# A change to a kernel

A Trainium2 kernel in raw Bass. Each change is traced through the code before it is run; then its result is given, and at the end why.

## The inputs

From the reference program:

~~~python
kernel_name = 'mk_gnn_resnorm_d4_gnn_r8_8be140'
~~~

The reference program's inputs, by name, type and shape:

~~~text
x: float32 [6250, 128]
src: int32 [106250]
dst: int32 [106250]
edge_attr_32: float32 [106250, 32]
edge_attr_50: float32 [106250, 50]
edge_weight: float32 [106250]
L0_gnn_Wq: float32 [8, 128, 16]
L0_gnn_bq: float32 [8, 16]
L0_gnn_Wk: float32 [8, 128, 16]
L0_gnn_bk: float32 [8, 16]
L0_gnn_Wv: float32 [8, 128, 16]
L0_gnn_bv: float32 [8, 16]
L0_gnn_We: float32 [8, 16]
L0_gnn_Wskip: float32 [8, 128, 16]
L0_gnn_bskip: float32 [8, 16]
L0_gnn_Wo: float32 [128, 128]
L0_gnn_bo: float32 [128]
L0_gnn_gamma: float32 [128]
L0_gnn_beta: float32 [128]
L1_gnn_W1: float32 [128, 288]
L1_gnn_b1: float32 [128]
L1_gnn_W2: float32 [128, 128]
L1_gnn_b2: float32 [128]
L1_gnn_Wu: float32 [128, 128]
L1_gnn_bu: float32 [128]
L1_gnn_gamma: float32 [128]
L1_gnn_beta: float32 [128]
L2_gnn_mlp_w0: float32 [128, 50]
L2_gnn_mlp_b0: float32 [128]
L2_gnn_mlp_w2: float32 [128, 128]
L2_gnn_mlp_b2: float32 [128]
L2_gnn_lin1_w: float32 [128, 128]
L2_gnn_lin2_w: float32 [128, 128]
L2_gnn_lin2_b: float32 [128]
L2_gnn_lin_w: float32 [128, 128]
L2_gnn_lin_b: float32 [128]
L3_gnn_W_in: float32 [128, 128]
L3_gnn_b_in: float32 [128]
L3_gnn_W_out: float32 [128, 128]
L3_gnn_b_out: float32 [128]
L3_gnn_w_ih: float32 [384, 256]
L3_gnn_w_hh: float32 [384, 128]
L3_gnn_b_ih: float32 [384]
L3_gnn_b_hh: float32 [384]
~~~

## The kernel

This version passes the check below. Parts that the changes do not touch are left out, as marked.

~~~python
from contextlib import ExitStack
import concourse.bass as bass
from concourse import mybir
F32 = mybir.dt.float32
I32 = mybir.dt.int32
BF16 = mybir.dt.bfloat16
ALU = mybir.AluOpType
ACT = mybir.ActivationFunctionType
AX_X = mybir.AxisListType.X
PE_ENGINE = mybir.EngineType.PE
DVE_ENGINE = mybir.EngineType.DVE
SP_ENGINE = mybir.EngineType.SP
P = 128
N = 6250
E = 106250
F = 128
H = 8
D = F // H
A1, A2 = 32, 50
NB = -(-N // P)
NT = NB + 1
U = 4
R = 4
TILES = -(-(E // P + NB) // (U * R)) * U * R
BATCHES = TILES // U
SLOTS = TILES * P
CHUNK = -(-(E + P) // P)
EP = CHUNK * P
NOWHERE = 1 << 20
SU = 8
JC = -(-TILES // P)
SQ = 8
SP_PARTS = TILES // SQ
SL = SQ * P
# ... lines 35 to 41 stand in the diff
B1_0 = ACC_N
B1_N = 2 * H * SL - ACC_N
B2_0 = B1_0 + B1_N
B2_N = TILES * H
ARENA = B2_0 + B2_N
def at_least(eng, sem, value, tick):
    if isinstance(value, int):
        if value > 0:
            eng.wait_ge(sem, value)
        return
    eng.wait_ge(sem, value)
    eng.sem_inc(tick, 1)
def rounds(eng, count, ring, step, peeled=1):
    for k in range(peeled * ring):
        step(k, k // ring, k % ring)
    with eng.Fori(peeled, count // ring) as i:
        for r in range(ring):
            step(i * ring + r, i, r)
class Core:
    def __init__(self, nc):
        self.nc, self.used, self.w = nc, [], {}
    def semaphore(self, name):
# ... lines 64 to 69 left out
def arena(c, start, shape, dtype=F32):
# ... lines 71 to 82 left out
def wide(ap, n):
    return ap.unsqueeze(2).broadcast_to([ap.shape[0], ap.shape[1], n])
def over(ap, n):
    return ap.unsqueeze(1).broadcast_to([ap.shape[0], n, ap.shape[1]])
def stage_setup(nc, c, t):
    with ExitStack() as ctx:
        sem = lambda n: c.semaphore(n)
        loaded, base, ready, cleared = sem("su_loaded"), sem("su_base"), sem("su_ready"), sem("su_cleared")
        filled, ints, copied = sem("su_filled"), sem("su_ints"), sem("su_copied")
# ... lines 92 to 97 left out
        block = ctx.enter_context(nc.Block())
# ... lines 99 to 109 left out
        def _(pool):
            pool.iota(jint[:, :], [[1, TILES]], base=0, channel_multiplier=0).then_inc(ints, 1)
            pool.iota(pint[:, :], [[0, 8]], base=0, channel_multiplier=1).then_inc(ints, 1)
            pool.memset(c.ones[:, :], 1.0).then_inc(base, 1)
            pool.memset(c.ident[:, :], 0.0).then_inc(base, 1)
            pool.wait_ge(base, 2)
            pool.affine_select(out=c.ident[:, :], in_=c.ident[:, :], compare_op=ALU.not_equal, fill=1.0,
                               base=0, pattern=[[-1, P]], channel_multiplier=1).then_inc(base, 1)
            pool.affine_select(out=c.before[:, :], in_=c.ones[:, :], compare_op=ALU.is_gt, fill=0.0,
                               base=0, pattern=[[1, P]], channel_multiplier=-1).then_inc(base, 1)
            pool.affine_select(out=c.previous[:, :], in_=c.ones[:, :], compare_op=ALU.is_equal, fill=0.0,
                               base=1, pattern=[[-1, P]], channel_multiplier=1).then_inc(base, 1)
            pool.wait_ge(base, 5)
            pool.memset(fill[:, :], float(NOWHERE)).then_inc(filled, 1)
        @block.scalar
        def _(act):
            act.wait_ge(loaded, 16 * (len(loads) + 3))
            act.activation(c.src_f[:, :], c.src_i, ACT.Copy).then_inc(copied, 1)
            act.activation(c.dst_f[:, :], c.dst_i, ACT.Copy).then_inc(copied, 1)
        @block.vector
        def _(dve):
            dve.memset(c.x[:, N // P:NT, :], 0.0).then_inc(cleared, 1)
            dve.wait_ge(ints, 2)
            dve.tensor_copy(c.j[:, :], jint[:, :]).then_inc(ready, 1)
            dve.tensor_copy(c.part[:, :], pint[:, 0:1]).then_inc(ready, 1)
            dve.wait_ge(ready, 2)
            dve.tensor_scalar(c.bounds[:, :], c.j[:, 0:NB], float(P), float(P), ALU.mult, ALU.add).then_inc(ready, 1)
def stage_lists(nc, c, t):
    with ExitStack() as ctx:
        sem = lambda n: c.semaphore(n)
        sb = lambda n, s, d: ctx.enter_context(nc.sbuf_tensor(n, s, d))
# ... lines 141 to 147 stand in the diff
        whole = {s: sb(f"li_whole_{s}", [P, 1], I32) for s in "ds"}
        inside, past, wider = arena(c, B1_0, [TILES]), arena(c, B1_0 + TILES, [TILES]), sb("li_wider", [P, P], F32)
# ... lines 150 to 155 stand in the diff
        mask, mask2 = arena(c, B2_0 + TILES, [TILES]), arena(c, B2_0 + 2 * TILES, [TILES])
        half = TILES // 2
        ps = pb("li_ps", [P, 512], F32)
        psw = pb("li_psw", [P, 2, 512], F32)
        psb = pb("li_psb", [P, 2, 512], F32)
        psf = pb("li_psf", [P, 2, 512], F32)
        flat = {"src": t["src"], "dst": t["dst"], "w": t["edge_weight"]}
        block = ctx.enter_context(nc.Block())
        V = {}
        M = {name: n + 1 for n, name in enumerate([
            "dends", "dstarts", "dfirst", "cols", "dbucket", "sends", "sstarts", "sfirst", "sbucket", "base",
            "turnedsrc", "turneddst", "turnedw"])}
        @block.vector
        def _(dve):
            n = [0]
            def done(ins, name=None):
                n[0] += 1
                ins.then_inc(v, 1)
                if name:
                    V[name] = n[0]
                dve.wait_ge(v, n[0])
            def counts(side, key):
                def one(b):
                    return dve.tensor_scalar(junk[:, :], key[:, :], c.bounds[:, bass.ds(b, 1)], 0.0, ALU.is_lt,
                                             ALU.add, accum_out=count[side][:, bass.ds(b, 1)])
                base = 0 if side == "d" else NB
                if base:
                    dve.wait_ge(counted, base)
                one(0).then_inc(counted, 1)
                with dve.Fori(1, NB) as b:
                    at_least(dve, counted, b + base, tick)
                    one(b).then_inc(counted, 1)
                dve.wait_ge(counted, base + NB)
            def tiles_of(side):
                s = small[side][0:NB, :]
                dve.wait_ge(m, M[side + "ends"])
                done(dve.tensor_copy(s[:, 0:1], ps[0:NB, 0:1]), side + "ends")
                dve.wait_ge(m, M[side + "starts"])
# ... lines 194 to 199 left out
                dve.wait_ge(m, M[side + "first"])
                done(dve.tensor_copy(s[:, 4:5], ps[0:NB, 2:3]))
                done(dve.tensor_tensor(s[:, 5:6], s[:, 4:5], s[:, 3:4], ALU.add))
                done(dve.scalar_tensor_tensor(out=s[:, 6:7], in0=s[:, 4:5], scalar=-float(P), in1=s[:, 1:2],
                                              op0=ALU.mult, op1=ALU.add))
                done(dve.tensor_scalar(past[0:NB, :], c.j[0:NB, :], s[:, 5:6], None, ALU.is_ge), side + "past")
            counts("d", c.dst_f)
            tiles_of("d")
            s = small["d"][0:NB, :]
            done(dve.tensor_scalar(inside[0:NB, :], c.j[0:NB, :], s[:, 4:5], None, ALU.is_ge))
# ... lines 210 to 215 stand in the diff
                done(dve.tensor_scalar(cols_f[0:q, k:k + 1], c.part[0:q, :], float(P), float(k * P * P), ALU.mult, ALU.add))
# ... lines 217 to 222 stand in the diff
                                              op0=ALU.mult, op1=ALU.add))
                done(dve.tensor_copy(bucket_f[:, at], psb[:, h, 0:half]))
            done(dve.tensor_scalar(c.edge0, mask[32:33, :], float(E - 1), None, ALU.min))
            done(dve.tensor_copy(c.bucket_d, bucket_f[0:1, :]), "dused")
            counts("s", c.src_f)
            tiles_of("s")
            dve.wait_ge(m, M["sbucket"])
            for h in range(2):
                at = slice(h * half, (h + 1) * half)
                done(dve.tensor_scalar(c.window_s[:, at], psb[:, h, 0:half], float(P), None, ALU.mult))
                done(dve.tensor_copy(c.bucket_s[:, at], psb[64:65, h, 0:half]))
            done(dve.tensor_scalar(slot0[:, :], c.ident[0:NB, 0:NB], small["s"][0:NB, 4:5], float(P), ALU.mult, ALU.mult))
            done(dve.tensor_copy(own[:, :], count["s"][:, :]))
            done(dve.tensor_tensor(own[:, 1:NB], count["s"][:, 1:NB], count["s"][:, 0:NB - 1], ALU.subtract), "own")
            dve.wait_ge(m, M["base"])
            done(dve.tensor_scalar(c.base[:, :], ps[:, 64:64 + NB], -1.0, None, ALU.add))
# ... lines 239 to 244 stand in the diff
                    got = psf[:, h, 0:b - a]
                    if name == "src":
                        ins = dve.tensor_scalar(c.gather_d[:, a:b], got, float(N - 1), None, ALU.min)
                    elif name == "dst":
                        ins = dve.scalar_tensor_tensor(out=c.local_d[:, a:b], in0=bucket_f[:, a:b], scalar=-float(P), in1=got,
                                                       op0=ALU.mult, op1=ALU.add)
                    else:
                        ins = dve.tensor_copy(c.weight[:, a:b], got)
# ... lines 253 to 264 left out
            dve.wait_ge(sined, 1)
            done(dve.tensor_tensor(mask, mask2, mask2, ALU.mult))
            done(dve.tensor_scalar(c.cutoff[:, :], mask, -1.0, 1.0, ALU.mult, ALU.add))
        @block.gpsimd
        def _(pool):
            pool.wait_ge(v, V["columns"])
            for f, name in enumerate(["src", "dst", "w"]):
                table = flat[name].rearrange("(e one) -> e one", one=1)
                for k in range(JC):
# ... lines 274 to 279 stand in the diff
                act.wait_ge(gathered[f], 16 * JC)
                act.activation(fields[:, f, :, :], fields_i[:, f, :, :], ACT.Copy).then_inc(floats, 1)
            act.wait_ge(v, V["sine_arg"])
            act.activation(mask2, mask, ACT.Sin, scale=3.141592653589793).then_inc(sined, 1)
        @block.tensor
        def _(pe):
            n = [0]
# ... lines 287 to 290 left out
            for side in "ds":
                s = small[side]
                pe.wait_ge(counted, NB if side == "d" else 2 * NB)
                if side == "s":
                    pe.wait_ge(v, V["dused"])
                mark(pe.matmul(ps[0:NB, 0:1], count[side][:, :], c.ones[:, 0:1], start=True, stop=True), side + "ends")
                pe.wait_ge(v, V[side + "ends"])
                mark(pe.matmul(ps[0:NB, 1:2], c.previous[0:NB, 0:NB], s[0:NB, 0:1], start=True, stop=True), side + "starts")
                pe.wait_ge(v, V[side + "tiles"])
                mark(pe.matmul(ps[0:NB, 2:3], c.before[0:NB, 0:NB], s[0:NB, 3:4], start=True, stop=True), side + "first")
                if side == "d":
                    pe.wait_ge(v, V["wider"])
                    for k in range(JC):
                        q = min(P, TILES - k * P)
                        ins = pe.matmul(ps[0:q, 8 + k:9 + k], inside[0:NB, k * P:k * P + q], s[0:NB, 6:7], start=True, stop=True)
                    mark(ins, "cols")
                    for h in range(2):
                        pe.matmul(psw[:, h, 0:half], wider[0:NB, :], inside[0:NB, h * half:(h + 1) * half], start=True, stop=True)
# ... lines 309 to 314 stand in the diff
            mark(pe.matmul(ps[:, 64:64 + NB], c.ones[0:NB, :], slot0[:, :], start=False, stop=True), "base")
            for f, name in enumerate(["src", "dst", "w"]):
                if f < 2:
                    pe.wait_ge(floats, f + 1)
                else:
                    pe.wait_ge(gathered[2], 16 * JC)
                if f:
                    pe.wait_ge(v, V[f"took{['src', 'dst', 'w'][f - 1]}1"])
# ... lines 323 to 326 left out
def sweep(nc, c, name, sources, products, vector=None, scalar=None, store=None):
    with ExitStack() as ctx:
        sem = lambda n: c.semaphore(name + n)
        turned, copied, multiplied, tick = sem("_turned"), sem("_copied"), sem("_multiplied"), sem("_tick")
        staged = sem("_staged")
        fixed = ctx.enter_context(nc.sbuf_tensor(name + "_fixed", [P, 2, len(sources), P], F32))
        vec, sca = sem("_vector"), sem("_scalar")
        stored = [sem(f"_stored{q}") for q in range(2)]
        xt = ctx.enter_context(nc.sbuf_tensor(name + "_xt", [P, 2, len(sources), P], F32))
        ring = ctx.enter_context(nc.sbuf_tensor(name + "_ring", [P, 2, 384], F32)) if store else None
        pt = ctx.enter_context(nc.psum_tensor(name + "_pt", [P, 2, 512], F32))
# ... lines 338 to 340 left out
        block = ctx.enter_context(nc.Block())
        @block.gpsimd
        def _(pool):
            def step(k, i, q):
                at_least(pool, turned, k - 1, tick)
                for s, (src, m) in enumerate(sources):
                    pool.tensor_copy(fixed[:, q, s, 0:m], src(k)).then_inc(staged, 1)
            rounds(pool, NT, 2, step)
        @block.tensor
        def _(pe):
            def turn(k, q):
                at_least(pe, staged, n_src * (k + 1), tick)
                at_least(pe, copied, n_src * (k - 1), tick)
                for s, (src, m) in enumerate(sources):
                    ins = pe.transpose(pt[0:m, q, s * P:(s + 1) * P], fixed[:, q, s, 0:m], c.ident[:, :])
                ins.then_inc(turned, 1)
# ... lines 357 to 367 left out
            def step(k, i, q):
                turn(k, q)
                if not isinstance(k, int) or k > 0:
                    multiply(k - 1, 1 - q)
# ... lines 372 to 374 left out
        def _(act):
            def copy(k, q):
                at_least(act, turned, k + 1, tick)
                at_least(act, multiplied, k - 1, tick)
                for s, (src, m) in enumerate(sources):
                    act.activation(xt[0:m, q, s, :], pt[0:m, q, s * P:(s + 1) * P], ACT.Copy).then_inc(copied, 1)
# ... lines 381 to 387 left out
            def step(k, i, q):
                copy(k, q)
                if scalar and (not isinstance(k, int) or k > 0):
                    evacuate(k - 1, i if q else i - 1, 1 - q)
# ... lines 392 to 396 left out
            def _(dve):
                def step(k, i, q):
                    at_least(dve, multiplied, k + 1, tick)
                    vector(dve, k, po[:, q, :]).then_inc(vec, 1)
                rounds(dve, NT, 2, step)
# ... lines 402 to 404 left out
                def step(k, i, q):
                    at_least(sp, sca, k + 1, tick)
                    for dram, a, b in store(k):
                        sp.dma_start(dram, ring[:, q, a:b]).then_inc(stored[q], 16)
# ... lines 409 to 413 left out
        done = c.semaphore(name + "_done")
        block = ctx.enter_context(nc.Block())
# ... lines 416 to 422 left out
        def _(dve):
            run(dve, "v")
        @block.scalar
        def _(act):
            run(act, "s")
def norm_steps(c, y, squares, small, gamma=None, beta=None, residual=None, out=None):
    s, r = small[:, 0, :], small[:, 1, :]
    steps = [
# ... lines 431 to 454 left out
def gather_rows(pool, c, table, index, ring, index_ready, arrived, freed, tick):
    def step(k, i, r):
        at_least(pool, index_ready, k + 1, tick)
        for sem, per in freed:
            if isinstance(sem, list):
                at_least(pool, sem[r], per * i, tick)
            else:
                at_least(pool, sem, per * (k - R + 1), tick)
        for u in range(U):
            pool.indirect_dma_start(ring[:, r, u, :], None, table, bass.IndirectOffsetOnAxis(index[:, r, u:u + 1], 0))\
                .then_inc(arrived[r], 16)
    rounds(pool, BATCHES, R, step)
def take_index(act, source, index, k, i, r, arrived, index_ready, tick):
    at_least(act, arrived[r], i * 16 * U, tick)
    act.activation(index[:, r, :], source[:, bass.ds(k * U, U)], ACT.Copy).then_inc(index_ready, 1)
def is_first(k):
    return isinstance(k, int) and k == 0
def loaded_values(nc, row, k, engine, top):
# ... lines 473 to 478 stand in the diff
        at_least(dve, added, k * U + u, tick)
        to = acc[:, bass.ds(which[u], 1), 0:width].rearrange("p one f -> p (one f)")
        dve.tensor_tensor(to, to, psum[:, u, 0:width], ALU.add).then_inc(added, 1)
def stage_attention_scores(nc, c):
    with ExitStack() as ctx:
# ... lines 484 to 496 stand in the diff
            gather_rows(pool, c, c.kv, index, ring, index_ready, arrived, [(producted, 1), (kept, 16)], tick)
# ... lines 498 to 551 stand in the diff
                at_least(dve, reduced, k - 1, tick)
# ... lines 553 to 588 stand in the diff
        v, m, s = (c.semaphore("mx_" + n) for n in ("v", "m", "s"))
        sb = lambda n, shape: ctx.enter_context(nc.sbuf_tensor("mx_" + n, shape, F32))
        a = arena(c, ACC0, [H, SL])[0:SP_PARTS, :, :]
        b = arena(c, ACC0 + H * SL, [H, SL])[0:SP_PARTS, :, :]
        pen, keys = sb("pen", [P, SL + 2]), sb("keys", [P, SL])
        ends, carry = sb("ends", [P, 4, H]), sb("carry", [P, 2, H])
        row = sb("row", [H, 10, P])
        pt = ctx.enter_context(nc.psum_tensor("mx_pt", [P, 4, 512], F32))
        Q = SP_PARTS
        pieces = [(h, g) for h in range(H) for g in range(SQ // 4)]
        block = ctx.enter_context(nc.Block())
        V, M, S = {}, {}, {}
# ... lines 601 to 608 left out
        def _(dve):
            n = [0]
            def done(ins, name=None):
                n[0] += 1
                ins.then_inc(v, 1)
                if name:
                    V[name] = n[0]
                dve.wait_ge(v, n[0])
            dve.wait_ge(s, S[f"keys{SQ // 4 - 1}"])
# ... lines 618 to 711 left out
        def _(act):
            for n, name in enumerate(takes):
                act.wait_ge(m, M[name])
                src = pt[0:Q, n % 4, :]
                if name.startswith("keys"):
                    g = int(name[4:])
                    to = keys[0:Q, g * 512:(g + 1) * 512]
                else:
                    h, g = int(name[2]), int(name[3])
                    to = a[:, h, g * 512:(g + 1) * 512]
# ... lines 722 to 724 left out
def stage_attention_sums(nc, c):
    with ExitStack() as ctx:
        sem = lambda n: c.semaphore("as_" + n)
        sb = lambda n, s, d: ctx.enter_context(nc.sbuf_tensor("as_" + n, s, d))
        acc = arena(c, ACC0, [NT, C_END])
        ring = sb("ring", [P, R, U, F], F32)
        hot, msg = sb("hot", [P, 2, U, P], F32), sb("msg", [P, 2, U, C_END], F32)
        slot, rec = sb("slot", [P, R, SU], I32), sb("rec", [P, R, SU, 2], F32)
        pa = ctx.enter_context(nc.psum_tensor("as_pa", [P, 2, U, 256], F32))
        arrived, scattered = [sem(f"arrived{r}") for r in range(R)], [sem(f"scattered{r}") for r in range(R)]
        hots, made, summed, added, packed, start, tick = (sem(n) for n in ("hots", "made", "summed", "added", "packed", "start", "tick"))
        block = ctx.enter_context(nc.Block())
        S_BATCHES = CHUNK // SU
        @block.gpsimd
        def _(pool):
            def step(k, i, r):
                at_least(pool, packed, 3 * (k + 1), tick)
                for u in range(SU):
                    pool.indirect_dma_start(c.records, bass.IndirectOffsetOnAxis(slot[:, r, u:u + 1], 0), rec[:, r, u, :], None,
                                            bounds_check=SLOTS - 1, oob_is_err=False).then_inc(scattered[r], 16)
            rounds(pool, S_BATCHES, R, step)
            for r in range(R):
                pool.wait_ge(scattered[r], 16 * SU * S_BATCHES // R)
        @block.scalar
        def _(act):
            def step(k, i, r):
                at_least(act, scattered[r], 16 * SU * i, tick)
                act.activation(slot[:, r, :], c.slot_of[:, bass.ds(k * SU, SU)], ACT.Copy).then_inc(packed, 1)
                act.activation(rec[:, r, :, 0], c.dst_f[:, bass.ds(k * SU, SU)], ACT.Copy).then_inc(packed, 1)
                act.activation(rec[:, r, :, 1], c.src_f[:, bass.ds(k * SU, SU)], ACT.Copy).then_inc(packed, 1)
            rounds(act, S_BATCHES, R, step)
        @block.sync
        def _(sp):
            def step(k, i, r):
                at_least(sp, made, 4 * (k - R + 1), tick)
                sp.dma_start(ring[:, r, :, :].rearrange("p u f -> p (u f)"), c.values[bass.ds(k, 1), :, :, :].rearrange("one p u f -> p (one u f)"))\
                    .then_inc(arrived[r], 16)
            rounds(sp, BATCHES, R, step)
        @block.tensor
        def _(pe):
            def step(k, i, r):
# ... lines 766 to 772 left out
                ins.then_inc(summed, 1)
            rounds(pe, BATCHES, R, step)
        @block.vector
        def _(dve):
            dve.memset(acc, 0.0).then_inc(start, 1)
            dve.memset(msg[:, :, :, C_CNT:C_END], 1.0).then_inc(start, 1)
            dve.wait_ge(start, 2)
            def make(k, i, r):
# ... lines 781 to 803 stand in the diff
        sem = lambda n: c.semaphore(name + n)
        sb = lambda n, s, d=F32: ctx.enter_context(nc.sbuf_tensor(name + n, s, d))
        pb = lambda n, s: ctx.enter_context(nc.psum_tensor(name + n, s, F32))
        index, ring = sb("index", [P, R, U], I32), sb("ring", [P, R, U, F])
        hot = sb("hot", [P, R, U, P])
        width_a = F + 1 if layer is None else F
        pa = pb("pa", [P, 2, U, 256 if layer is None else F])
        arrived, attributes = [sem(f"arrived{r}") for r in range(R)], [sem(f"attributes{r}") for r in range(R)]
        index_ready, hots, summed, added, start, tick = (sem(n) for n in ("index", "hots", "summed", "added", "start", "tick"))
        turned, copied, first, second, third, sent, ready = (sem(n) for n in ("turned", "copied", "first", "second", "third", "sent", "ready"))
        if layer:
            width = A1 if layer == 1 else A2
            attr = sb("attr", [width, R, U * P])
            msg = sb("msg", [P, 2, U, P])
            tmp = sb("tmp", [P, 2, U, P])
            ph = pb("ph", [P, 2, U, F])
            pt = pb("pt", [P, 2, U, P])
        if layer == 1:
            hot_t = sb("hot_t", [P, 2, U, P], BF16)
# ... lines 823 to 827 left out
        block = ctx.enter_context(nc.Block())
        @block.gpsimd
        def _(pool):
            gather_rows(pool, c, table, index, ring, index_ready, arrived, [(freed, 1)], tick)
# ... lines 832 to 834 left out
                def step(k, i, r):
                    e0 = loaded_values(nc, c.edge0, k, SP_ENGINE, E - 1)
                    at_least(sp, ready, k - R + 1, tick)
                    for u in range(U):
                        sp.dma_start(attr[:, r, u * P:(u + 1) * P], attr_dram[:, bass.ds(e0[u], P)]).then_inc(attributes[r], 16)
                rounds(sp, BATCHES, R, step)
        @block.scalar
        def _(act):
# ... lines 843 to 863 left out
            def step(k, i, r):
                take_index(act, gather, index, k, i, r, arrived, index_ready, tick)
                if layer and not is_first(k):
                    work(k - 1, i if r else i - 1, (r - 1) % R)
                if layer == 1 and not (isinstance(k, int) and k < 2):
                    relu(k - 2, i if r > 1 else i - 1, (r - 2) % R)
            rounds(act, BATCHES, R, step)
            last = BATCHES - 1
# ... lines 872 to 877 left out
        def _(pe):
            def turn(k, i, r):
# ... lines 880 to 890 left out
            def hidden(k, i, r):
                q = r % 2
                if layer == 1:
                    which = loaded_values(nc, buckets, k, PE_ENGINE, NT - 1)
# ... lines 895 to 972 left out
            def add(k, i, r):
                at_least(dve, summed, k + 1, tick)
                add_to_buckets(nc, dve, acc, buckets, pa[:, r % 2, :, :], width_a, k, added, tick)
# ... lines 976 to 1014 left out
def load_weights(nc, c, ctx, t, name, natural=(), rows=(), wide_rows=()):
    loaded = c.semaphore(name + "_weights")
    loads = []
    for group, how in ((natural, 0), (rows, 0), (wide_rows, 1)):
        for attr, src in group:
            src = t[src] if isinstance(src, str) else src
            tile = ctx.enter_context(nc.sbuf_tensor(name + "_" + attr, [P, src.shape[1]] if how else list(src.shape), F32))
# ... lines 1022 to 1024 left out
        block = inner.enter_context(nc.Block())
        @block.sync
        def _(sp):
            for to, src in loads:
                sp.dma_start(to, src).then_inc(loaded, 16)
            sp.wait_ge(loaded, 16 * len(loads))
# ... lines 1031 to 1041 left out
        c.alpha = arena(c, B2_0, [TILES, H])
        c.query_parts = [arena(c, n * NT * QW // 2, [NT, QW], BF16) for n in range(3)]
        def keep(k):
            return [(tile_rows(c.kv3, k), 0, 2 * F), (tile_rows(c.skip, k), 2 * F, 3 * F)]
# ... lines 1046 to 1057 left out
        acc, heads, y = arena(c, ACC0, [NT, C_END]), arena(c, B1_0, [NT, F]), arena(c, B2_0, [NT, F])
# ... lines 1059 to 1075 left out
def load_whole(nc, c, to, table, name):
    with ExitStack() as ctx:
        loaded = c.semaphore(name + "_loaded")
        block = ctx.enter_context(nc.Block())
        @block.sync
        def _(sp):
            sp.dma_start(to, table.rearrange("t p f -> p t f")).then_inc(loaded, 16)
            sp.wait_ge(loaded, 16)
def edge_mlp_layer(nc, c, t, small):
    with ExitStack() as ctx:
        load_weights(nc, c, ctx, t, "l1", natural=[(n, "L1_" + n) for n in ("w1s", "w1d", "w1e", "w2", "b2_col", "wu")],
                     rows=[("b1", "L1_b1"), ("bu", "L1_bu")], wide_rows=[("gamma", "L1_gamma"), ("beta", "L1_beta")])
        acc, full, mid, y = arena(c, ACC0, [NT, F]), arena(c, ACC0, [NT, F]), arena(c, B1_0, [NT, F]), arena(c, B2_0, [NT, F])
# ... lines 1089 to 1098 left out
        with ExitStack() as inner:
            made = c.semaphore("l1_made")
            took = c.semaphore("l1_took")
# ... lines 1102 to 1104 left out
            def _(pe):
                pe.matmul(pw[:, 0:F], c.w["w2"][:, :], c.w["wu"][:, :], start=True, stop=True).then_inc(made, 1)
                pe.matmul(pw[:, F:2 * F], c.w["b2_col"][:, 0:1].broadcast_to([P, P]), c.w["wu"][:, :], start=True, stop=True).then_inc(made, 1)
            @block.vector
            def _(dve):
                dve.wait_ge(made, 2)
                dve.tensor_copy(w_both[:, :], pw[:, 0:F]).then_inc(took, 1)
                dve.tensor_copy(b_both[:, :], pw[:, F:2 * F]).then_inc(took, 1)
# ... lines 1113 to 1124 left out
        acc, h1, z = arena(c, ACC0, [NT, F]), arena(c, B1_0, [NT, F]), arena(c, B2_0, [NT, F])
# ... lines 1126 to 1145 left out
        sem = lambda n: c.semaphore("re_" + n)
        loaded, stored, turned, took = sem("loaded"), sem("stored"), sem("turned"), sem("took")
        rec = arena(c, ACC0, [JC, 2 * P])
        ps = ctx.enter_context(nc.psum_tensor("re_ps", [P, 2, 2, 512], F32))
        full = TILES // P
        rest = TILES - full * P
        slots = c.records.rearrange("(j p) two -> j (p two)", p=P)
        block = ctx.enter_context(nc.Block())
        @block.sync
        def _(sp):
            sp.dma_start(c.table3.rearrange("t p f -> p t f"), c.x[:, :, :]).then_inc(stored, 16)
            sp.dma_start(rec[:, 0:full, :], slots[0:full * P, :].rearrange("(k j) f -> j k f", j=P)).then_inc(loaded, 16)
            sp.dma_start(rec[0:rest, full, :], slots[full * P:TILES, :]).then_inc(loaded, 16)
            sp.wait_ge(stored, 16)
# ... lines 1160 to 1168 left out
        def _(dve):
            dve.wait_ge(turned, 1)
            for h, (a, b) in enumerate(((0, 512), (512, TILES))):
                dve.tensor_scalar(gather_s[:, a:b], ps[:, 0, h, 0:b - a], float(N - 1), None, ALU.min).then_inc(took, 1)
                dve.tensor_tensor(local_s[:, a:b], ps[:, 1, h, 0:b - a], c.window_s[:, a:b], ALU.subtract).then_inc(took, 1)
def gated_layer(nc, c, t, small, out):
    with ExitStack() as ctx:
# ... lines 1176 to 1188 left out
        with ExitStack() as inner:
            made = c.semaphore("l3_made")
            took = c.semaphore("l3_took")
# ... lines 1192 to 1194 left out
            def _(pe):
                pe.matmul(pw[:, 0, 0:3 * F], c.w["w_in"][:, :], c.w["wih1"][:, :], start=True, stop=True).then_inc(made, 1)
                pe.matmul(pw[:, 1, 0:3 * F], c.w["w_out"][:, :], c.w["wih2"][:, :], start=True, stop=True).then_inc(made, 1)
                pe.matmul(pw[0:1, 2, 0:3 * F], c.w["b_in_col"][:, :], c.w["wih1"][:, :], start=True, stop=True).then_inc(made, 1)
                pe.matmul(pw[0:1, 3, 0:3 * F], c.w["b_out_col"][:, :], c.w["wih2"][:, :], start=True, stop=True).then_inc(made, 1)
# ... lines 1200 to 1202 left out
                def done(ins):
                    n[0] += 1
                    ins.then_inc(took, 1)
                    dve.wait_ge(took, n[0])
# ... lines 1207 to 1225 left out
        with ExitStack() as last:
            stored = c.semaphore("stored")
# ... lines 1228 to 1230 left out
            def _(sp):
                sp.dma_start(out[0:whole, :].rearrange("(t p) f -> p t f", p=P), y[:, 0:N // P, :]).then_inc(stored, 16)
                sp.dma_start(out[whole:N, :], y[0:N - whole, N // P, :]).then_inc(stored, 16)
                sp.wait_ge(stored, 32)
def stage_gates(nc, c, fwd, rev, seen, p_in, p_out, bias, y):
    with ExitStack() as ctx:
        sem = lambda n: c.semaphore("ga_" + n)
        turned, copied, multiplied, squashed, vec, tick = (sem(n) for n in ("turned", "copied", "multiplied", "squashed", "vec", "tick"))
# ... lines 1239 to 1241 left out
        new = ctx.enter_context(nc.sbuf_tensor("ga_new", [P, 2, F], F32))
        pt = ctx.enter_context(nc.psum_tensor("ga_pt", [P, 2, 512], F32))
        ps = ctx.enter_context(nc.psum_tensor("ga_ps", [P, 2, 512], F32))
# ... lines 1245 to 1249 left out
        block = ctx.enter_context(nc.Block())
        @block.gpsimd
        def _(pool):
            def step(k, i, q):
                at_least(pool, turned, k - 1, tick)
                for n, src in enumerate((at_tile(fwd, k, 0, F), at_tile(rev, k, 0, F), at_tile(c.x, k))):
                    pool.tensor_copy(fixed[:, q, n, :], src).then_inc(staged, 1)
                pool.tensor_copy(flags[:, q, :], at_tile(seen, k)).then_inc(staged, 1)
            rounds(pool, NT, 2, step)
        @block.tensor
        def _(pe):
            def turn(k, q):
# ... lines 1262 to 1279 left out
            def step(k, i, q):
                turn(k, q)
                if not is_first(k):
                    multiply(k - 1, 1 - q)
# ... lines 1284 to 1286 left out
        def _(act):
            def copy(k, q):
# ... lines 1289 to 1291 left out
                for n in range(2):
                    act.activation(st[:, q, n, :], ps[0:1, q, n * P:(n + 1) * P], ACT.Copy).then_inc(copied, 1)
# ... lines 1294 to 1299 left out
            def step(k, i, q):
                copy(k, q)
                if not is_first(k):
                    squash(k - 1, 1 - q)
# ... lines 1304 to 1306 left out
        def _(dve):
            def step(k, i, q):
                n, x, to = new[:, q, :], at_tile(c.x, k), at_tile(y, k)
# ... lines 1310 to 1315 left out
                dve.tensor_tensor(to, x, n, ALU.subtract).then_inc(vec, 1)
                at_least(dve, vec, VEC * k + 3, tick)
                dve.tensor_tensor(to, to, z, ALU.mult).then_inc(vec, 1)
                at_least(dve, vec, VEC * k + 4, tick)
                dve.tensor_tensor(to, to, n, ALU.add).then_inc(vec, 1)
            rounds(dve, NT, 2, step)
            dve.wait_ge(vec, VEC * NT)
            dve.tensor_tensor(y, y, c.x[:, :, :], ALU.add).then_inc(vec, 1)
def gnn_kernel(nc, t, out):
    c = Core(nc)
    scratch = lambda name, shape: nc.dram_tensor(name, shape, F32, kind="Internal").ap()
# ... lines 1327 to 1332 stand in the diff
    c.table = c.table3.rearrange("t p f -> (t p) f")
    c.attr1, c.attr2 = t["edge_attr_32"], t["edge_attr_50"]
    with ExitStack() as ctx:
        sb = lambda ctx, name, shape, dt=F32: ctx.enter_context(nc.sbuf_tensor(name, shape, dt))
        c.arena = sb(ctx, "arena", [P, ARENA])
        c.x = sb(ctx, "nodes", [P, NT, F])
        c.ident, c.ones = sb(ctx, "ident", [P, P]), sb(ctx, "ones", [P, P])
        c.j, c.part, c.bounds = sb(ctx, "j", [P, TILES]), sb(ctx, "part", [P, 1]), sb(ctx, "bounds", [P, NB])
        c.gather_d, c.local_d, c.weight, c.cutoff = (sb(ctx, n, [P, TILES]) for n in ("gather_d", "local_d", "weight", "cutoff"))
# ... lines 1342 to 1345 left out
        c.bucket_d, c.edge0, c.bucket_s = ints[0:1, :], ints[32:33, :], ints[64:65, :]
# ... lines 1347 to 1349 left out
            c.base = sb(early, "base", [P, NB])
            with ExitStack() as first:
                c.before, c.previous = sb(first, "before", [P, P]), sb(first, "previous", [P, P])
# ... lines 1353 to 1362 left out
def kernel(**inputs):
# ... lines 1364 to 1370 left out
    at = {
# ... lines 1372 to 1400 left out
~~~

## The check

Each version is built for the chip and then run in the instruction-level simulator with its race detector on. The run must end, and the outputs must be finite and agree with the reference within bounds. A version can fail by a data race, a semaphore race, a deadlock, NaN or inf, wrong values, a read of memory that it has not written, or a refusal by the build. The simulator fills memory that was never written with NaN and refuses most reads of bytes that still belong to an earlier tile.

## Change 1, to the kernel above

~~~diff
--- before.py
+++ after.py
@@ -35,7 +35,7 @@
 FAR = -1.0e30
 LN_EPS = 1e-5
 LOG2 = 0.6931471805599453
-assert CHUNK % SU == 0 and (CHUNK // SU) % R == 0 and TILES % SQ == 0 and NB <= BATCHES // R - 1
+assert R == 4 and CHUNK % SU == 0 and (CHUNK // SU) % R == 0 and TILES % SQ == 0 and NB <= BATCHES // R - 1
 C_EX, C_EW, C_CNT, C_END = F, F + H, F + 2 * H, F + 2 * H + 1
 QW = F + H
 ACC0, ACC_N = 0, NT * C_END + 6
@@ -141,7 +141,7 @@
         pb = lambda n, s, d: ctx.enter_context(nc.psum_tensor(n, s, d))
         counted, tick, v, m = sem("li_counted"), sem("li_tick"), sem("li_v"), sem("li_m")
         gathered, floats, turned = [sem(f"li_gathered{i}") for i in range(3)], sem("li_floats"), sem("li_turned")
-        sined = sem("li_sined")
+        sined, stored = sem("li_sined"), sem("li_stored")
         junk = sb("li_junk", [P, CHUNK], F32)
         count = {s: sb(f"li_count_{s}", [P, NB], F32) for s in "ds"}
         small = {s: sb(f"li_small_{s}", [P, 8], F32) for s in "ds"}
@@ -150,6 +150,8 @@
         slot0 = sb("li_slot0", [NB, NB], F32)
         own = sb("li_own", [P, NB], F32)
         cols_f, cols_i = sb("li_cols_f", [P, 8], F32), sb("li_cols_i", [P, 8], I32)
+        bucket_c = sb("li_bucket_c", [P, 8], F32)
+        rows_bf = arena(c, ACC0 + 4 * 1024, [JC, P], BF16)
         fields_i = arena(c, ACC0, [2, JC, P], I32)
         fields = arena(c, B1_0 + 2 * TILES, [3, JC, P])
         bucket_f = arena(c, B2_0, [TILES])
@@ -210,6 +212,7 @@
             done(dve.tensor_tensor(inside[0:NB, :], inside[0:NB, :], past[0:NB, :], ALU.subtract))
             done(dve.tensor_scalar(wider[0:NB, :], c.ones[0:NB, :], s[:, 6:7], None, ALU.mult), "wider")
             done(dve.memset(cols_f[:, :], 0.0))
+            done(dve.memset(bucket_c[:, :], 0.0))
             dve.wait_ge(m, M["cols"])
             for k in range(JC):
                 q = min(P, TILES - k * P)
@@ -217,6 +220,9 @@
                 done(dve.tensor_tensor(cols_f[0:q, k:k + 1], cols_f[0:q, k:k + 1], ps[0:q, 8 + k:9 + k], ALU.add))
             done(dve.tensor_scalar(cols_i[:, :], cols_f[:, :], float(E - 1), None, ALU.min), "columns")
             dve.wait_ge(m, M["dbucket"])
+            for k in range(JC):
+                q = min(P, TILES - k * P)
+                done(dve.tensor_scalar(bucket_c[0:q, k:k + 1], ps[0:q, 16 + k:17 + k], -float(P), None, ALU.mult))
             for h in range(2):
                 at = slice(h * half, (h + 1) * half)
                 done(dve.scalar_tensor_tensor(out=mask[32:33, at], in0=c.j[32:33, at], scalar=float(P), in1=psw[32:33, h, 0:half],
@@ -239,6 +245,10 @@
             done(dve.tensor_scalar(c.src_i, c.src_i, 7, None, ALU.arith_shift_right))
             done(dve.tensor_copy(c.src_bucket[:, :], c.src_i))
             done(dve.tensor_scalar(c.slot_of[:, :], c.src_bucket[:, :], float(NB), float(4 * SLOTS), ALU.is_ge, ALU.mult))
+            dve.wait_ge(floats, 2)
+            for k in range(JC):
+                q = min(P, TILES - k * P)
+                done(dve.tensor_scalar(rows_bf[0:q, k, :], fields[0:q, 1, k, :], bucket_c[0:q, k:k + 1], None, ALU.add), "rows")
             for f, name in enumerate(["src", "dst", "w"]):
                 dve.wait_ge(m, M["turned" + name])
                 for h, (a, b) in enumerate(((0, 512), (512, TILES))):
@@ -274,6 +284,13 @@
                     to = fields[:, 2, k, :] if name == "w" else fields_i[:, f, k, :]
                     pool.indirect_dma_start(to, None, table, bass.IndirectOffsetOnAxis(cols_i[:, k:k + 1], 0))\
                         .then_inc(gathered[f], 16)
+        @block.sync
+        def _(sp):
+            sp.wait_ge(v, V["rows"])
+            full, rest = TILES // P, TILES % P
+            sp.dma_start(c.local_rows[0:full * P, :].rearrange("(k j) f -> j k f", j=P), rows_bf[:, 0:full, :]).then_inc(stored, 16)
+            sp.dma_start(c.local_rows[full * P:TILES, :], rows_bf[0:rest, full, :]).then_inc(stored, 16)
+            sp.wait_ge(stored, 32)
         @block.scalar
         def _(act):
             for f in range(2):
@@ -309,6 +326,10 @@
                 pe.wait_ge(v, V[side + "past"])
                 for h in range(2):
                     ins = pe.matmul(psb[:, h, 0:half], c.ones[0:NB, :], past[0:NB, h * half:(h + 1) * half], start=True, stop=True)
+                if side == "d":
+                    for k in range(JC):
+                        q = min(P, TILES - k * P)
+                        ins = pe.matmul(ps[0:q, 16 + k:17 + k], past[0:NB, k * P:k * P + q], c.ones[0:NB, 0:1], start=True, stop=True)
                 mark(ins, side + "bucket")
             pe.wait_ge(v, V["own"])
             pe.matmul(ps[:, 64:64 + NB], c.before[:, :], own[:, :], start=True, stop=False)
@@ -473,6 +494,24 @@
     return nc.values_load_multi_w_load_instructions(
         row[:, bass.ds(k * U, U)], engines=(engine,), min_val=0, max_val=top,
         skip_runtime_bounds_check_because="the vector engine made them within these bounds")[1]
+class Adds:
+    def __init__(self, nc, dve, acc, buckets, psum, width, k, summed, added, tick):
+        self.which = loaded_values(nc, buckets, k, DVE_ENGINE, NT - 1)
+        self.dve, self.acc, self.psum, self.width, self.k, self.added, self.tick = dve, acc, psum, width, k, added, tick
+        at_least(dve, summed, k + 1, tick)
+    def one(self, u):
+        at_least(self.dve, self.added, self.k * U + u, self.tick)
+        to = self.acc[:, bass.ds(self.which[u], 1), 0:self.width].rearrange("p one f -> p (one f)")
+        self.dve.tensor_tensor(to, to, self.psum[:, u, 0:self.width], ALU.add).then_inc(self.added, 1)
+def between(adds, steps):
+    for n in range(max(U, len(steps))):
+        if n < len(steps):
+            steps[n]()
+        if adds is not None and n < U:
+            adds.one(n)
+def load_local_rows(sp, c, rows, k, r, arrived):
+    src = c.local_rows[bass.ds(k * U, U), :].rearrange("(one u) f -> one (u f)", one=1)
+    sp.dma_start(rows[:, r, :], src.broadcast_to([P, U * P])).then_inc(arrived[r], 16)
 def add_to_buckets(nc, dve, acc, buckets, psum, width, k, added, tick):
     which = loaded_values(nc, buckets, k, DVE_ENGINE, NT - 1)
     for u in range(U):
@@ -484,13 +523,13 @@
         sem = lambda n: c.semaphore("at_" + n)
         sb = lambda n, s, d: ctx.enter_context(nc.sbuf_tensor("at_" + n, s, d))
         index, ring = sb("index", [P, R, U], I32), sb("ring", [P, R, U, 2 * F], F32)
-        hot, hot_t, prod, we = sb("hot", [P, 2, U, P], F32), sb("hot_t", [P, 2, U, P], BF16), sb("prod", [P, 2, U, F], F32), sb("we", [P, 2, U, H], F32)
+        rows, hot_t, prod, we = sb("rows", [P, R, U * P], BF16), sb("hot_t", [P, R, U, P], BF16), sb("prod", [P, 2, U, F], F32), sb("we", [P, 2, U, H], F32)
         rank, match = sb("rank", [P, CHUNK], F32), sb("match", [P, CHUNK], F32)
-        pt = ctx.enter_context(nc.psum_tensor("at_pt", [P, 2, U, P], F32))
         pq = ctx.enter_context(nc.psum_tensor("at_pq", [P, 2, U, 256], F32))
         index_ready, arrived, kept = sem("index"), [sem(f"arrived{r}") for r in range(R)], [sem(f"kept{r}") for r in range(R)]
-        hots, turned, copied, queried, producted, reduced, weighed, scored, ranked, tick = (
-            sem(n) for n in ("hots", "turned", "copied", "queried", "producted", "reduced", "weighed", "scored", "ranked", "tick"))
+        rows_in = [sem(f"rows{r}") for r in range(R)]
+        hots, queried, producted, reduced, weighed, scored, ranked, tick = (
+            sem(n) for n in ("hots", "queried", "producted", "reduced", "weighed", "scored", "ranked", "tick"))
         block = ctx.enter_context(nc.Block())
         @block.gpsimd
         def _(pool):
@@ -498,54 +537,42 @@
         @block.sync
         def _(sp):
             def step(k, i, r):
+                at_least(sp, hots, k - R + 1, tick)
+                load_local_rows(sp, c, rows, k, r, rows_in)
+                if not is_first(k):
+                    keep(k - 1, i if r else i - 1, (r - 1) % R)
+            def keep(k, i, r):
                 at_least(sp, arrived[r], 16 * U * (i + 1), tick)
                 sp.dma_start(c.values[bass.ds(k, 1), :, :, :].rearrange("one p u f -> p (one u) f"), ring[:, r, :, F:2 * F]).then_inc(kept[r], 16)
             rounds(sp, BATCHES, R, step)
+            keep(BATCHES - 1, BATCHES // R - 1, R - 1)
             for r in range(R):
                 sp.wait_ge(kept[r], 16 * BATCHES // R)
         @block.scalar
         def _(act):
-            def copy(k, q):
-                at_least(act, turned, k + 1, tick)
-                at_least(act, queried, k - 1, tick)
-                act.activation(hot_t[:, q, :, :], pt[:, q, :, :], ACT.Copy).then_inc(copied, 1)
-            def step(k, i, r):
-                take_index(act, c.gather_d, index, k, i, r, arrived, index_ready, tick)
-                if not is_first(k):
-                    copy(k - 1, (r - 1) % 2)
-            rounds(act, BATCHES, R, step)
-            copy(BATCHES - 1, 1)
+            rounds(act, BATCHES, R, lambda k, i, r: take_index(act, c.gather_d, index, k, i, r, arrived, index_ready, tick))
         @block.tensor
         def _(pe):
-            def turn(k, q):
+            def step(k, i, r):
+                q = r % 2
+                which = loaded_values(nc, c.bucket_d, k, PE_ENGINE, NT - 1)
                 at_least(pe, hots, k + 1, tick)
-                at_least(pe, copied, k - 1, tick)
-                for u in range(U):
-                    ins = pe.transpose(pt[:, q, u, :], hot[:, q, u, :], c.ident[:, :])
-                ins.then_inc(turned, 1)
-            def query(k, q):
-                which = loaded_values(nc, c.bucket_d, k, PE_ENGINE, NT - 1)
-                at_least(pe, copied, k + 1, tick)
                 at_least(pe, weighed, k - 1, tick)
                 at_least(pe, producted, k - 1, tick)
                 for u in range(U):
                     for n, part in enumerate(c.query_parts):
-                        ins = pe.matmul(pq[:, q, u, 0:QW], hot_t[:, q, u, :],
+                        ins = pe.matmul(pq[:, q, u, 0:QW], hot_t[:, r, u, :],
                                         part[:, bass.ds(which[u], 1), :].rearrange("p one f -> p (one f)"),
                                         start=(n == 0), stop=(n == 2))
                 ins.then_inc(queried, 1)
-            def step(k, i, r):
-                turn(k, r % 2)
-                if not is_first(k):
-                    query(k - 1, (r - 1) % 2)
             rounds(pe, BATCHES, R, step)
-            query(BATCHES - 1, 1)
         @block.vector
         def _(dve):
-            def one_hot(k, q):
-                at_least(dve, turned, k - 1, tick)
-                dve.tensor_tensor(hot[:, q, :, :], over(c.j[:, 0:P], U), wide(c.local_d[:, bass.ds(k * U, U)], P), ALU.is_equal).then_inc(hots, 1)
-            def score(k, i, r):
+            def one_hot(k, i, r):
+                at_least(dve, rows_in[r], 16 * (i + 1), tick)
+                at_least(dve, queried, k - R + 1, tick)
+                dve.tensor_scalar(hot_t[:, r, :, :].rearrange("p u f -> p (u f)"), rows[:, r, :], c.part[:, 0:1], None, ALU.is_equal).then_inc(hots, 1)
+            def products(k, i, r):
                 q = r % 2
                 at_least(dve, queried, k + 1, tick)
                 at_least(dve, arrived[r], 16 * U * (i + 1), tick)
@@ -553,36 +580,52 @@
                 dve.tensor_tensor(prod[:, q, :, :], pq[:, q, :, 0:F], ring[:, r, :, 0:F], ALU.mult).then_inc(producted, 1)
                 at_least(dve, scored, k - 1, tick)
                 dve.tensor_tensor(we[:, q, :, :], pq[:, q, :, F:QW], wide(c.weight[:, bass.ds(k * U, U)], H), ALU.mult).then_inc(weighed, 1)
+            def head_sums(k, r):
                 at_least(dve, producted, k + 1, tick)
                 to = c.alpha[:, bass.ds(k * U, U), :].rearrange("p u h -> p (u h)")
-                dve.tensor_reduce(to, prod[:, q, :, :].rearrange("p u (h d) -> p (u h) d", d=D), AX_X, ALU.add).then_inc(reduced, 1)
+                dve.tensor_reduce(to, prod[:, r % 2, :, :].rearrange("p u (h d) -> p (u h) d", d=D), AX_X, ALU.add).then_inc(reduced, 1)
+            def finish(k, r):
                 at_least(dve, reduced, k + 1, tick)
                 at_least(dve, weighed, k + 1, tick)
-                dve.tensor_tensor(to, to, we[:, q, :, :].rearrange("p u h -> p (u h)"), ALU.add).then_inc(scored, 1)
-            def rank_bucket(b):
-                at_least(dve, ranked, b * 4, tick)
-                dve.tensor_scalar(match[:, :], c.src_bucket[:, :], c.j[:, bass.ds(b, 1)], None, ALU.is_equal).then_inc(ranked, 1)
-                at_least(dve, ranked, b * 4 + 1, tick)
-                dve.tensor_tensor_scan(rank[:, :], c.ones[:, 0:1].broadcast_to([P, CHUNK]), match[:, :], c.base[:, bass.ds(b, 1)], ALU.mult, ALU.add).then_inc(ranked, 1)
-                at_least(dve, ranked, b * 4 + 2, tick)
-                dve.tensor_tensor(rank[:, :], rank[:, :], match[:, :], ALU.mult).then_inc(ranked, 1)
-                at_least(dve, ranked, b * 4 + 3, tick)
-                dve.tensor_tensor(c.slot_of[:, :], c.slot_of[:, :], rank[:, :], ALU.add).then_inc(ranked, 1)
-            def step(k, i, r):
-                one_hot(k, r % 2)
-                if not is_first(k):
-                    score(k - 1, i if r else i - 1, (r - 1) % R)
+                to = c.alpha[:, bass.ds(k * U, U), :].rearrange("p u h -> p (u h)")
+                dve.tensor_tensor(to, to, we[:, r % 2, :, :].rearrange("p u h -> p (u h)"), ALU.add).then_inc(scored, 1)
+            def rank_bucket(b, part):
+                at_least(dve, ranked, b * 4 + part, tick)
+                if part == 0:
+                    ins = dve.tensor_scalar(match[:, :], c.src_bucket[:, :], c.j[:, bass.ds(b, 1)], None, ALU.is_equal)
+                if part == 1:
+                    ins = dve.tensor_tensor_scan(rank[:, :], c.ones[:, 0:1].broadcast_to([P, CHUNK]), match[:, :],
+                                                 c.base[:, bass.ds(b, 1)], ALU.mult, ALU.add)
+                if part == 2:
+                    ins = dve.tensor_tensor(rank[:, :], rank[:, :], match[:, :], ALU.mult)
+                if part == 3:
+                    ins = dve.tensor_tensor(c.slot_of[:, :], c.slot_of[:, :], rank[:, :], ALU.add)
+                ins.then_inc(ranked, 1)
+            def step(k, i, r, bucket=None):
+                known = k if isinstance(k, int) else R
+                one_hot(k, i, r)
+                if known >= 2:
+                    head_sums(k - 2, (r - 2) % R)
+                if known >= 1:
+                    products(k - 1, i if r else i - 1, (r - 1) % R)
+                if known >= 2:
+                    finish(k - 2, (r - 2) % R)
+                if bucket is not None:
+                    rank_bucket(bucket, r)
             for r in range(R):
-                step(r, 0, r)
-            rank_bucket(0)
+                step(r, 0, r, 0)
             with dve.Fori(1, NB) as i:
                 for r in range(R):
-                    step(i * R + r, i, r)
-                rank_bucket(i)
+                    step(i * R + r, i, r, i)
             with dve.Fori(NB, BATCHES // R) as i:
                 for r in range(R):
                     step(i * R + r, i, r)
-            score(BATCHES - 1, BATCHES // R - 1, R - 1)
+            last = BATCHES - 1
+            head_sums(last - 1, R - 2)
+            products(last, BATCHES // R - 1, R - 1)
+            finish(last - 1, R - 2)
+            head_sums(last, R - 1)
+            finish(last, R - 1)
             dve.wait_ge(scored, BATCHES)
 def stage_attention_max(nc, c):
     with ExitStack() as ctx:
@@ -781,23 +824,24 @@
                 q = r % 2
                 at = bass.ds(k * U, U)
                 ex = c.alpha[:, at, :]
-                at_least(dve, summed, k - 1, tick)
-                at_least(dve, arrived[r], 16 * (i + 1), tick)
-                dve.tensor_tensor(hot[:, q, :, :], over(c.j[:, 0:P], U), wide(c.local_d[:, at], P), ALU.is_equal).then_inc(made, 1)
-                dve.tensor_copy(msg[:, q, :, C_EX:C_EW], ex).then_inc(made, 1)
-                dve.tensor_tensor(msg[:, q, :, C_EW:C_CNT], ex, wide(c.weight[:, at], H), ALU.mult).then_inc(made, 1)
-                dve.tensor_tensor(msg[:, q, :, 0:F].rearrange("p u (h d) -> p u h d", d=D),
-                                  ex.unsqueeze(3).broadcast_to([P, U, H, D]),
-                                  ring[:, r, :, :].rearrange("p u (h d) -> p u h d", d=D), ALU.mult).then_inc(made, 1)
-            def add(k, r):
-                at_least(dve, summed, k + 1, tick)
-                add_to_buckets(nc, dve, acc, c.bucket_d, pa[:, r % 2, :, :], C_END, k, added, tick)
+                def one_hot():
+                    at_least(dve, summed, k - 1, tick)
+                    dve.tensor_tensor(hot[:, q, :, :], over(c.j[:, 0:P], U), wide(c.local_d[:, at], P), ALU.is_equal).then_inc(made, 1)
+                def exps():
+                    dve.tensor_copy(msg[:, q, :, C_EX:C_EW], ex).then_inc(made, 1)
+                    dve.tensor_tensor(msg[:, q, :, C_EW:C_CNT], ex, wide(c.weight[:, at], H), ALU.mult).then_inc(made, 1)
+                def messages():
+                    at_least(dve, arrived[r], 16 * (i + 1), tick)
+                    dve.tensor_tensor(msg[:, q, :, 0:F].rearrange("p u (h d) -> p u h d", d=D),
+                                      ex.unsqueeze(3).broadcast_to([P, U, H, D]),
+                                      ring[:, r, :, :].rearrange("p u (h d) -> p u h d", d=D), ALU.mult).then_inc(made, 1)
+                return [one_hot, exps, messages]
+            def adds(k, r):
+                return Adds(nc, dve, acc, c.bucket_d, pa[:, r % 2, :, :], C_END, k, summed, added, tick)
             def step(k, i, r):
-                make(k, i, r)
-                if not is_first(k):
-                    add(k - 1, (r - 1) % R)
+                between(None if is_first(k) else adds(k - 1, (r - 1) % R), make(k, i, r))
             rounds(dve, BATCHES, R, step)
-            add(BATCHES - 1, R - 1)
+            between(adds(BATCHES - 1, R - 1), [])
             dve.wait_ge(added, BATCHES * U)
 def stage_edges(nc, c, name, table, acc, buckets, gather, local, layer=None):
     with ExitStack() as ctx:
@@ -1327,6 +1371,7 @@
     c.records = scratch("records", (SLOTS, 2))
     c.kv3 = scratch("keys_values", (NT, P, 2 * F))
     c.kv = c.kv3.rearrange("t p f -> (t p) f")
+    c.local_rows = nc.dram_tensor("local_rows", (TILES, P), BF16, kind="Internal").ap()
     c.skip = scratch("skip", (NT, P, F))
     c.values = scratch("edge_values", (BATCHES, P, U, F))
     c.table3 = scratch("table", (NT, P, F))
~~~

### Trace

1. Hunks in order.
- The assert gains `R == 4`.
- stage_lists adds semaphore `stored`, SBUF `bucket_c` [P,8], and arena view `rows_bf` (float 4096, [7,128] BF16).
- DVE adds a memset of `bucket_c`, 7 reads of `ps[0:q, 16+k]` after "dbucket", and 7 writes of `rows_bf` after `floats`.
- A new SP program makes two stores to `c.local_rows`.
- PE adds 7 matmuls into `ps[0:q, 16+k]` before the "dbucket" mark.
- New helpers: `Adds`, `between`, `load_local_rows`.
- The scores stage drops `hot`, `pt`, `turned` and `copied`; it adds `rows` and `rows_in`, widens `hot_t` to R slots, and splits score into products/head_sums/finish.
- The sums stage interleaves adds with makes.
- `local_rows` is a DRAM scratch of (880,128) BF16.

2. Constants. NB=49, NT=50, TILES=880, BATCHES=220, CHUNK=832, JC=7, full=6, rest=112, half=440, B1_0=7256, B2_0=16384. The assert holds: 832/8=104, 104%4=0, 49<=54.

3. Is `rows_bf` clear of other arena views? It spans floats 4096..4544. `fields_i` spans 0..1792, `fields` starts at 7256+1760, and `bucket_f` at 16384. `query_parts` covers 0..10200 but is created for the later attention stage. Whether `c.src_i` is an arena view is in lines left out. No printed view overlaps.

4. Are the values right? `past` holds 1 where a bucket's end is at or before the tile. `past[:, tiles].T @ ones[0:49, 0:1]` gives the bucket index per tile on partition j, for tile k*128+j. `fields[j,1,k,:]` holds that tile's dst values, so `rows_bf` = dst − 128·bucket, the same number as `local_d`, untransposed. In BF16, integers up to 256 are exact, and anything outside 0..127 cannot round into 0..127. The equality with `c.part` is therefore sound. Partition 0:112 for k=6 matches `rest`.

5. Ordering of the store. `done(..., "rows")` leaves V["rows"] at the last k. SP waits on it, stores 2×16 and waits for 32 before the block ends. DVE waits `floats` ≥ 2, which ACT raises after `gathered[0]` and `gathered[1]`. Those gathers need only "columns", already passed, so no cycle forms.

6. Who else touches the bank of `ps`? `ps` is [P,512] F32, exactly one 2 KiB bank. On side d, PE runs:
- `ps[0:q, 8+k]` ×7, then `mark(ins, "cols")`;
- two `psw` matmuls;
- `pe.wait_ge(v, V[side + "past"])`;
- two `psb` matmuls;
- the new `ps[0:q, 16+k]` ×7.

DVE on its side, after `dve.wait_ge(m, M["cols"])`, runs 14 instructions. Seven of them read `ps[0:q, 8+k:9+k]`, and "columns" follows.

Question: does anything hold PE's column-16 writes until those reads finish? The only PE wait after "cols" is on V["dpast"]. "past" is the last `done` in `tiles_of("d")`, before `inside` and "wider". PE had already passed V["wider"] before the cols matmuls, so the "past" wait is met at once. No printed PE wait before these writes names "columns" or any count of v after "wider". DVE's "dbucket" wait comes after its column-8 reads, but it orders DVE after PE, not PE after DVE.

So DVE reads at partitions 0..127, columns 8..14, and PE writes at partitions 0..127, columns 16..22, are unordered in one bank. The Trainium skill's PSUM page says that a TensorE write with a VectorE access in the same bank and quadrant raises a collision even at disjoint columns, and asks that PSUM be guarded by bank × quadrant. Before the change, the next `ps` write after "cols" was "sends", behind V["dused"], which follows every such read. The added matmuls lose that guard.

7. How close in time? Between "cols" and the first new write stand four 440-column matmuls; DVE has 14 small instructions, each waiting on its own completion. The two spans are of similar size, so an actual overlap is possible but not certain. As an ordering matter there is no edge at all.

8. The later read of `ps[0:q,16+k]` is fine: the "dbucket" increment rides on the last of those matmuls, and matmuls complete in order. PE then waits for "dused" before touching `ps`. No accumulation is open, so the `start=True` clears harm nothing.

9. Scores, SP against DVE. `rows[r]` is reloaded after `hots` ≥ k−3, meaning batch k−4 has been consumed. `rows_in[r]` has one DMA in flight, waited at 16(i+1). `hot_t[r]` is rewritten after `queried` ≥ k−3, meaning batch k−4 has been read. Both are sound at k=0, k=4 (i=1) and k=219 (i=54).

10. Scores, DVE chain. Step k runs one_hot(k), head_sums(k−2), products(k−1), finish(k−2). products(k−1) needs `reduced` ≥ k−2, given by head_sums(k−3) one step before, and `scored` ≥ k−2, given by finish(k−3) in step k−1. PE at batch k−1 needs `weighed` and `producted` ≥ k−2, given in step k−2+1. There is no cycle. The tail handles 218 and 219 and then `scored` = 220.

11. SP `keep(k-1)` waits for arrival of k−1. Pool's gather k waits for `kept` of k−4 and `producted` ≥ k−3. SP at step k needs `hots` k−3 first, which DVE reaches without needing rows k. No deadlock. The final `keep(219, 54, 3)` is issued, so `kept[r]` reaches 880.

12. Ranking: `rank_bucket(b, r)` with r=0..3 waits 4b+part, b=0 peeled and 1..48 looped, 196 increments in all; each part follows the previous one's completion.

13. Sums: `adds(k-1)` waits `summed` ≥ k before one_hot(k). PE can finish k−1 because its four `made` increments came in step k−1. `exps` overwrites `msg[q]` only after that wait. Increments stay four per batch. The broadcast source in `load_local_rows` is a DRAM read, and the DMA page allows a repeated source. The SBUF growth in scores is 2 KiB; the whole sum cannot be formed from the printed lines.

14. Weighing. The data flow, values and waits of the scores and sums stages close. What remains is step 6: PE's new writes into the bank of `ps` race DVE's reads of columns 8..14, with no semaphore between. The forecast is a PSUM bank conflict, reported as a data race. The doubt is whether the detector judges by bank rather than by bytes or by actual overlap.

Verdict before the run: it fails with a data race (chance of passing: 36 in 100).

### Result

The version failed with a data race.

~~~text
PsumBankConflict: PSUM bank conflict (core 0): DVE READ(li_ps) and the earlier PE WRITE(li_ps) both use PSUM bank 0, partitions 0-31, and nothing orders them: the earlier instruction is PE instruction #19 and engine DVE is only synchronized with PE instructions through #10.
Prior Instruction I-446 :  PE Matmult out=[dt.float32@li_ps_set+20:[[512, 128], [1, 1]]] in=[dt.float32@ones_set:[[128, 49], [1, 1]], dt.float32@arena_set+8648:[[23424, 49], [1, 128]]] start_tensor_calc=True stop_tensor_calc=True tile_size=(64, 128) tile_position=(0, 0) 
Current Instruction I-161 : DVE TensorTensor wait:S[li_v]>=17 out=[dt.float32@li_cols_f_set:[[8, 128], [1, 1]]] in=[dt.float32@li_cols_f_set:[[8, 128], [1, 1]], dt.float32@li_ps_set+8:[[512, 128], [1, 1]]] op=AluOpType.add  update:S[li_v]++1
~~~

## Trying a fix

Step 6 found it. PE #19 writes `li_ps+20`, the k=4 matmul of `ps[0:q, 16 + k:17 + k]`; DVE's add at `li_v` 17 reads `li_ps+8`, k=0. DVE knows PE only through #10, the last "cols" matmul. PE needs a wait on "columns".

~~~diff
--- before.py
+++ after.py
@@ -328,4 +328,5 @@
                     ins = pe.matmul(psb[:, h, 0:half], c.ones[0:NB, :], past[0:NB, h * half:(h + 1) * half], start=True, stop=True)
                 if side == "d":
+                    pe.wait_ge(v, V["columns"])
                     for k in range(JC):
                         q = min(P, TILES - k * P)
~~~

V["columns"] follows all seven reads of columns 8 to 14, so no new write can meet them. DVE reaches "columns" needing only "cols", already marked, so no cycle forms. The later reads stay behind "dbucket" and the next `ps` writes behind "dused". No space or count changes. The remaining risk is a later fault that this one hid, for instance an arena overlap of `rows_bf` or a slip in the scores stage. Chance of passing: 87 in 100.

The patched version passed the check.

The patched version passed, so the race is gone and no second fault showed; it was not run on a chip. The patch cures the fault: "columns" comes one instruction after the last column-8-to-14 read. It gives up only the overlap of the seven new matmuls with DVE's work up to there. Reading #10 as the last "cols" matmul counts the printed matmuls and guesses that lines 287 to 290 hold none.

## Why change 1 failed

The rule, in the message and on the Trainium skill's PSUM page alike, is that PE and DVE accesses to one bank and quadrant must be ordered, disjoint columns included.

In the original kernel the same DVE reads were safe because the next `ps` write, "sends", waited on V["dused"].

On a chip the page gives `PSUM_COLLISION` and wrong reads where the two overlap in time; that overlap was not run.

The trace in hindsight. The forecast was right, and step 6 decided it.

One step is false. Step 10 says `weighed` and `producted` ≥ k−2 are "given in step k−2+1". Step j runs products(j−1), so products(k−3) runs in step k−2. The absence of a cycle still holds.

The result settles the doubt in step 14: the checker judged by bank and quadrant and asked for an order rather than an observed overlap. The timing doubt in step 7 stays open for a chip.

Step 13's claim about PE and `made` rests on left-out lines of the sums stage, and step 3 left `c.src_i` open. The patched version passed with both as they were.

To carry over. When a change adds matmuls into a PSUM bank that VectorE or ScalarE also uses, find, for each of their reads and writes in that bank and quadrant, the wait that orders it before or after the new matmuls. Disjoint columns do not replace it, and a wait on a count already passed orders nothing new.
